# A change to a kernel

A Trainium2 kernel in raw Bass. Each change is traced through the code before it is run; then its result is given, and at the end why.

## The inputs

From the reference program:

~~~python
kernel_name = 'mk_vit_tower_postln_d1_tok_img256_r4_991035'
~~~

The reference program's inputs, by name, type and shape:

~~~text
x: float32 [16, 3, 128, 128]
L0_tok_conv_w: float32 [64, 3, 16, 16]
L0_tok_conv_b: float32 [64]
L0_tok_ln_w: float32 [64]
L0_tok_ln_b: float32 [64]
L0_tok_qkv_w: float32 [192, 64]
L0_tok_qkv_b: float32 [192]
L0_tok_proj_w: float32 [64, 64]
L0_tok_proj_b: float32 [64]
L0_tok_ff_w1: float32 [256, 64]
L0_tok_ff_b1: float32 [256]
L0_tok_ff_w2: float32 [64, 256]
L0_tok_ff_b2: float32 [64]
L0_attn_Wq: float32 [64, 64]
L0_attn_bq: float32 [64]
L0_attn_Wk: float32 [64, 64]
L0_attn_bk: float32 [64]
L0_attn_Wv: float32 [64, 64]
L0_attn_bv: float32 [64]
L0_attn_beta: float32 [2]
L0_ffn_ln1_w: float32 [64]
L0_ffn_ln2_w: float32 [64]
L0_ffn_wq: float32 [64, 64]
L0_ffn_wk: float32 [32, 64]
L0_ffn_wv: float32 [32, 64]
L0_ffn_wo: float32 [64, 64]
L0_ffn_router_w: float32 [8, 64]
L0_ffn_w1: float32 [8, 170, 64]
L0_ffn_w2: float32 [8, 64, 170]
L0_ffn_w3: float32 [8, 170, 64]
~~~

## The kernel

This version passes the check below. Parts that the changes do not touch are left out, as marked.

~~~python
import math
from contextlib import ExitStack
import concourse.bass as bass
from concourse import mybir
ALU = mybir.AluOpType
ACT = mybir.ActivationFunctionType
AX = mybir.AxisListType.X
F32 = mybir.dt.float32
F32R = mybir.dt.float32r
BF16 = mybir.dt.bfloat16
P = 128
B, C, IMG, PATCH = 16, 3, 128, 16
GRID = IMG // PATCH
N = GRID * GRID
D = 64
HALF = 64
COLS = B * N * D // P
HC = COLS // 2
# ... lines 19 to 24 left out
NE, HID = 8, 170
REST = HID - P
PER_REST = P // REST
RESTS = -(-NE // PER_REST)
CH = RESTS + NE
UPBUF = 3
def experts_of(chunk):
    if chunk < RESTS:
        return range(chunk * PER_REST, min((chunk + 1) * PER_REST, NE))
    return range(chunk - RESTS, chunk - RESTS + 1)
DOWN_AT = [D * n for n in range(CH + 1)]
EPS = 1e-5
EPS_RMS = 1e-6
XW = 2 * COLS + D
PAIR = 4 * HC
PACK_A = dict(ident=P, conv_b=1, centring=P, pos=N, ln_w=1, ln_b=1, ln2=1)
PACK_B = dict(ff1=FF, ff1_b=2, ff2=2 * D, ff2_b=1, wq=P, wk=P, wv=P, proj=P, bq=2, bk=1, bv=1, bp=1,
# ... lines 42 to 45 left out
PACK_D = dict(up=2 * CH * P)
PACK_E = dict(down=DOWN_AT[CH])
# ... lines 48 to 56 left out
def build(nc, x0, x1, pack_a, pack_b, pack_c, pack_d, pack_e, out):
    with ExitStack() as ctx:
# ... lines 59 to 61 left out
        def sem(name):
            if name not in made:
                made[name] = ctx.enter_context(nc.semaphore(name))
            return made[name]
        idle_bf = sb("idle_bf", [P, 512], BF16)
        PS = ctx.enter_context(nc.psum_tensor("PS", [P, 8, 512], F32))
# ... lines 68 to 70 left out
        up_w = sb("up_w", [P, 2 * CH * P])
        up_hi = sb("up_hi", [P, 2 * CH * P], F32R)
        up_lo = sb("up_lo", [P, 2 * CH * P], F32R)
        down_w = sb("down_w", [P, DOWN_AT[CH]])
        def a(name):
            return A[:, columns(PACK_A, name)]
        def b(name):
            return Bp[:, columns(PACK_B, name)]
# ... lines 79 to 81 left out
        shared_f = sb("shared_f", [P, 4 * COLS])
        shared_h = sb("shared_h", [P, CH * 2 * COLS])
        x0_sb = shared_x[:, 0:KCH // 2 * (PAIR + 2 * D)].rearrange("q (n c) -> q n c", n=KCH // 2)
        x1_sb = shared_x[:, KCH // 2 * (PAIR + 2 * D):KCH * XW].rearrange("q (n c) -> q n c", n=KCH // 2)
        kf = sb("kf", [P, COLS])
        emb = kf
        means = sb("means", [P, DOWN_AT[CH] // D])
        squares = sb("squares", [P, COLS])
        normed = sb("normed", [P, COLS])
# ... lines 91 to 100 left out
        h0 = sb("h0", [P, COLS])
        hidden = shared_f[:, :].rearrange("q (m s c) -> q m s c", m=2, s=2)
        f1 = sb("f1", [P, COLS])
        h2 = sb("h2", [P, COLS])
        h3 = sb("h3", [P, COLS])
        qf = sb("qf", [P, COLS])
# ... lines 107 to 111 left out
        shifted = sb("shifted", [P, 2, COLS])
        probs = sb("probs", [P, 2, COLS])
        attended = sb("attended", [P, COLS])
        bias = sb("bias", [P, N])
        q2_bias = sb("q2_bias", [P, 1])
        q2 = qf
        k2 = sb("k2", [P, COLS])
        v2 = sb("v2", [P, W8, D + 1])
        s2 = sb("s2", [P, COLS])
        on = s2[:, :].rearrange("q (w d) -> q w d", d=D)
        s2_top = sb("s2_top", [P, W8])
        s2_shift = sb("s2_shift", [P, COLS])
# ... lines 124 to 127 left out
        h4 = sb("h4", [P, COLS])
        h4n = kf
        h4f = h0
        rope = shared_f[:, :].rearrange("q (k c) -> q k c", k=4)
        kr = sb("kr", [P, COLS])
# ... lines 133 to 138 left out
        h5 = f1
        h45 = attended
# ... lines 141 to 145 left out
        gate = shared_f[:, 0:UPBUF * COLS].rearrange("q (k c) -> q k c", k=UPBUF)
        hh = shared_h[:, 0:CH * 2 * COLS].rearrange("q (c s t) -> q c s t", c=CH, s=2)
        small = {k: sb("r_" + k, [P, 8, NE]) for k in
                 ("logits", "shift", "silu_minus", "silu_plus", "over_plus", "minus_exp", "rank1", "below1", "others", "more", "rank2",
                  "below2", "below", "chosen", "weights")}
        few = {k: sb("r_" + k, [P, 8]) for k in
               ("top", "sum", "first_rank", "second", "second_rank", "total", "total_eps", "rtotal")}
        route_parts = sb("route_parts", [P, 4, 4, 2, 2 * NE])
# ... lines 154 to 159 stand in the diff
        total = k2
        h6 = kf
        out_sb = normed
        CONSTS = (1.0, EPS, EPS_RMS, EPS_RMS * EPS, -1.0)
        def const(value):
            n = CONSTS.index(value)
            return consts[:, n:n + 1]
        values_and_centring = Cp[:, columns(PACK_C, "av").start:columns(PACK_C, "centring").stop]
        def two_products(g, k):
            return PS[:, 4 * g + 2, :].rearrange("q (u k c) -> q u k c", u=2, k=2)[:, :, k]
        def tiles(t):
            return t[:, :].rearrange("q (t d) -> q t d", d=D)
        def half(t, g):
            return t[:, g * HC:(g + 1) * HC]
        def vo_part(h2, p, g):
            return vo[HALF * h2:HALF * h2 + HALF, p, 4 * g:4 * g + 4, :, h2, 0:HD]
        def vo3_part(h2, p, g):
            return vo3[HALF * h2:HALF * h2 + HALF, p, 4 * g:4 * g + 4, :, h2, 0:FHD]
# ... lines 178 to 189 stand in the diff
        ROUTE_AT = 6
        ROUTE_TURN = 2 * CH - 2
        CENTRED_BANKS = (6, 7)
        QKV_AT = (((0, 0), (1, 0), (4, 0)), ((1, 0), (5, HC), (5, 0)))
        FFN1_BANKS = (6, 1)
        block = ctx.enter_context(nc.Block())
        @block.sync
        def _(sp):
# ... lines 198 to 203 left out
            sp.dma_start(up_w[:, :], pack_d).then_inc(sem("up_w_loaded"), 16)
# ... lines 205 to 207 left out
            for g in range(2):
                sp.wait_ge(sem("out_normed"), g + 1)
                sp.dma_start(rows[0][:, 2 * g:2 * g + 2], tiles(out_sb).rearrange("q (u s) d -> q u s d", s=2)[:, 2 * g:2 * g + 2, 0])\
# ... lines 211 to 213 left out
        def _(pe):
            mm, tp = nc.tensor.matmul, nc.tensor.transpose
            ident = a("ident")
            def stay_awake(n, bank, cols=512):
                for _ in range(n):
                    mm(PS[:, bank, 0:cols], idle_bf[:, 0:P], idle_bf[:, 0:cols], start=True, stop=True)
            def conv_products(g, n):
                pe.wait_ge(sem(f"x_loaded{g}_{n}"), 16)
                piece = x1_sb if g else x0_sb
                for k in range(2):
                    for s in range(2):
                        m = mm(PS[HALF * s:HALF * s + HALF, 4 + g, 0:HC], x0_sb[:, n, PAIR + k * D:PAIR + (k + 1) * D],
# ... lines 226 to 232 stand in the diff
                    t = mm(PS[:, CENTRED_BANKS[g], (u % 2) * P:(u % 2 + 1) * P], emb[:, u * P:(u + 1) * P], a("centring"),
                           start=True, stop=True)
                t.then_inc(sem("emb_centred"), 1)
            def turn_embedding(g):
                pe.wait_ge(sem("ln0_normed"), g + 1)
                for u in (2 * g, 2 * g + 1):
                    t = tp(PS[:, 4 + g, (u % 2) * P:(u % 2 + 1) * P], normed[:, u * P:(u + 1) * P], ident)
                t.then_inc(sem("emb_turned"), 1)
# ... lines 241 to 252 left out
                        r = slice(HALF * s, HALF * s + HALF)
                        t = mm(PS[r, bank, 0:HC], b("ff2")[:, m * D:(m + 1) * D],
                               hidden[:, m, s, g * HC:(g + 1) * HC], start=(m == 0), stop=(m == 1))
                t.then_inc(sem(name + "_down"), 1)
            def values(src, w, wide, bank, g):
                for u in (2 * g, 2 * g + 1):
                    at = (u % 2) * 2 * wide
                    t = mm(PS[:, bank, at:at + 2 * wide], src[:, u * P:(u + 1) * P], w, start=True, stop=True)
# ... lines 261 to 267 stand in the diff
                values(f1, b("wv"), D, 4 + g, g).then_inc(sem("v1_mm"), 1)
            def scores1(w):
                if w % 4 == 0:
                    pe.wait_ge(sem("q1_act"), w // 4 + 1)
                    pe.wait_ge(sem("k1_act"), w // 4 + 1)
                    pe.wait_ge(sem("k1_dve"), 3 * (w // 4 + 1))
                if w >= 2:
                    pe.wait_ge(sem("att1_shifted"), w - 1)
# ... lines 276 to 301 left out
                               vo[:, of % 2, (w // 2) * 2 + s, ch].rearrange("q e d -> q (e d)"), start=True, stop=True)
                t.then_inc(sem("att1_mixed"), 1)
            def mixed_to_features(name, bank, g):
                pe.wait_ge(sem(name + "_divided"), g + 1)
                for k in range(2):
                    t = tp(PS[:, bank, k * P:(k + 1) * P], s2[:, (2 * g + k) * P:(2 * g + k + 1) * P], ident)
                t.then_inc(sem(name + "_back"), 1)
            def project1(g):
# ... lines 310 to 316 stand in the diff
            conv_products(0, 1)
            stay_awake(1, 3)
            conv_products(0, 2)
            stay_awake(2, 3, 256)
            pe.wait_ge(sem("pack_a_loaded"), 16)
            centre_embedding(0)
            conv_products(1, 0)
            conv_products(1, 1)
# ... lines 325 to 330 left out
            ffn_down("ffn1", 0, FFN1_BANKS[0])
# ... lines 332 to 339 left out
            ffn_down("ffn1", 1, FFN1_BANKS[1])
# ... lines 341 to 375 left out
            for g in range(2):
                pe.wait_ge(sem("q2_act"), g + 1)
                mm(PS[:, 4 * g, 0:HC].rearrange("q (w n) -> q w n", n=N), ident, bias[:, :].unsqueeze(1).to_broadcast([P, 4, N]),
# ... lines 379 to 415 left out
            def turned_pair(g, pair):
                pe.wait_ge(sem("h4f_ready"), g + 1)
                for n, name in enumerate(pair):
                    t = mm(PS[:, 1 + 4 * g + (pair[0] == "fq"), n * HC:(n + 1) * HC], c(name), half(h4f, g), start=True, stop=True)
# ... lines 420 to 459 left out
            def open3(g):
                pe.wait_ge(sem("h4_ready"), g + 1)
                mm(PS[:, 4 * g, 0:HC], ident, half(h4, g), start=True, stop=True, skip_group_check=True)
# ... lines 463 to 516 left out
            for n in range(2 * CH):
                g, ch = n // CH, n % CH
# ... lines 519 to 528 left out
                if n >= UPBUF:
                    pe.wait_ge(sem("hh_ready"), n - UPBUF + 1)
                moving = xf[:, g].rearrange("q s c -> q (s c)")
                for v in range(2):
                    at = (2 * ch + v) * P
                    up = PS[:, UP_BANKS[n % UPBUF][v], :]
                    mm(up, up_hi[:, at:at + P], moving, start=True, stop=False)
                    mm(up, up_lo[:, at:at + P], moving, start=False, stop=True).then_inc(sem("up_mm"), 1)
            def expert_down(e, bank, tok):
                pe.wait_ge(sem("hh_ready"), CH + RESTS + e + 1)
                ch = RESTS + e
                for s in range(2):
                    t = mm(PS[HALF * s:HALF * s + HALF, bank, tok], down_w[:, DOWN_AT[ch]:DOWN_AT[ch] + D], hh[:, ch, s, tok],
# ... lines 542 to 548 stand in the diff
                        t = mm(PS[HALF * s:HALF * s + HALF, REST_BANKS[g], tok], down_w[:, DOWN_AT[ch]:DOWN_AT[ch] + D], hh[:, ch, s, tok],
                               start=(ch == 0), stop=(ch == RESTS - 1))
                t.then_inc(sem("rest_mm"), 1)
            def spread_routes(e):
                rows = slice(4 * NE * (e % 4), 4 * NE * (e % 4 + 1))
                mm(PS[:, SPREAD_BANKS[e], :], pick[rows, e, :], route_rows[rows, :], start=True, stop=True)\
                    .then_inc(sem("routes_spread"), 1)
            def spread_rests(t, group):
                rows = slice(4 * NE * group, 4 * NE * (group + 1))
                mm(PS[0:PER_REST * REST, REST_SPREAD_BANKS[t], :], pick_rest[rows, t, :], route_rows[rows, :], start=True, stop=True)\
                    .then_inc(sem("rests_spread"), 1)
            def turn_total(g):
                pe.wait_ge(sem("total_ready"), g + 1)
                for u in (2 * g, 2 * g + 1):
                    t = tp(PS[:, FINAL_BANKS[g], (u % 2) * P:(u % 2 + 1) * P], total[:, u * P:(u + 1) * P], ident)
                t.then_inc(sem("total_turned"), 1)
# ... lines 565 to 599 stand in the diff
            pe.wait_ge(sem("expert_weighted"), 3)
# ... lines 601 to 606 stand in the diff
            turn_total(1)
        @block.scalar
        def _(act):
            f = nc.scalar.activation
            def bring_table(func):
                f(table_use[:, :], const(1.0), func)
            def roots(name, dst, factor, eps):
                for g in range(2):
                    act.wait_ge(sem(name + "_sq_sum"), g + 1)
                    f(dst[:, 4 * g:4 * g + 4], sq_sums[:, 4 * g:4 * g + 4], ACT.Sqrt, scale=factor, bias=const(eps))\
                        .then_inc(sem(name + "_std"), 1)
            def gelus(name, u_banks, g, between=None):
                act.wait_ge(sem(name + "_up"), g + 1)
                for m in range(2):
                    if m == 1 and between:
                        between()
# ... lines 623 to 635 stand in the diff
            f(std[:, 0:4], sq_sums[:, 0:4], ACT.Sqrt, scale=1.0 / D, bias=const(EPS)).then_inc(sem("ln0_std"), 1)
            bring_table(ACT.Gelu_apprx_tanh)
# ... lines 638 to 644 stand in the diff
                    t = f(q_groups[:, 4 * g:4 * g + 4, h, :], PS[:, QKV_AT[g][0][0], 0:HC].rearrange("q (w n) -> q w n", n=N), ACT.Identity,
                          scale=b("group_mask")[:, h:h + 1], bias=b("bq")[:, h:h + 1])
                t.then_inc(sem("q1_act"), 1)
            def last_slot1(g):
                act.wait_ge(sem("kf_ready"), g + 1)
                f(k_slots[:, 4 * g:4 * g + 4, SLOTS - 1, :], half(kf, g).rearrange("q (w n) -> q w n", n=N), ACT.Copy,
                  scale=b("slot_mask")[:, SLOTS - 1:SLOTS]).then_inc(sem("k1_act"), 1)
            def values1(g):
                act.wait_ge(sem("v1_mm"), g + 1)
                src = PS[HALF:P, 4 + g, 0:HC].rearrange("q (t c e d) -> q t c e d", t=4, c=4, e=2)
                for h2_ in range(2):
                    t = f(vo_part(h2_, 1, g), src[:, :, :, h2_, :], ACT.Copy)
                t.then_inc(sem("v1_act"), 1)
            queries1(0)
            last_slot1(0)
            act.wait_ge(sem("vo_set"), 3)
            values1(0)
# ... lines 662 to 668 stand in the diff
                if w >= 2:
                    act.wait_ge(sem("att1_mixed"), w - 1)
                f(probs[:, w % 2, :], PS[:, w % 2, :], ACT.Exp, scale=scale1).then_inc(sem("att1_probs"), 1)
                if w == 0:
                    queries1(1)
                if w == 1:
                    last_slot1(1)
                if w == 2:
                    values1(1)
            for g in range(2):
                act.wait_ge(sem("att1_back"), g + 1)
                f(half(attended, g), PS[:, g, 0:HC], ACT.Copy).then_inc(sem("att1_ready"), 1)
# ... lines 681 to 683 left out
            for g in range(2):
                act.wait_ge(sem("q2_mm"), g + 1)
                f(half(q2, g), PS[:, 4 * g, 0:HC], ACT.Identity, scale=float(D) ** -0.5, bias=q2_bias[:, :])\
# ... lines 687 to 692 left out
            for g in range(2):
                act.wait_ge(sem("ln1_in"), g + 1)
                f(half(squares, g), half(sum2, g), ACT.Square).then_inc(sem("ln1_squared"), 1)
                at = slice(4 * g, 4 * g + 4)
                act.wait_ge(sem("ln1_sq_sum"), g + 1)
                f(std_rms[:, at], sq_sums[:, at], ACT.Sqrt, scale=(1.0 + EPS_RMS) / D, bias=const(EPS_RMS * EPS))\
                    .then_inc(sem("rms1_std"), 1)
            for g in range(2):
                act.wait_ge(sem("h4_turned"), g + 1)
                f(half(h4f, g), PS[:, 4 * g, 0:HC], ACT.Copy, scale=c("ln1")).then_inc(sem("h4f_ready"), 1)
                if g == 0:
                    bring_table(ACT.Exp)
            for g in range(2):
                act.wait_ge(sem("kr_ready"), g + 1)
                for h in range(2):
                    t = f(k3_heads[:, 4 * g:4 * g + 4, h, :], half(kr, g).rearrange("q (w n) -> q w n", n=N),
                          ACT.Copy, scale=c("fhead_mask")[:, h:h + 1])
                t.then_inc(sem("k3_ready"), 1)
            scale3 = float(FHD) ** -0.5
            def values3(g):
                act.wait_ge(sem("v3_mm"), g + 1)
                for h2_ in range(2):
                    for p in range(2):
                        src = PS[HALF * p:HALF * (p + 1), 3 + 4 * g, 0:P].rearrange(
                            "q (t c d) -> q t c d", t=4, c=FKV)
                        t = f(vo3_part(h2_, p, g), src, ACT.Copy)
# ... lines 719 to 724 left out
            def attended_copy3(g):
                act.wait_ge(sem("att3_back"), g + 1)
                f(half(attended3, g), PS[:, 3 + 4 * g, 0:HC], ACT.Copy).then_inc(sem("att3_ready"), 1)
            def squares3(g):
                act.wait_ge(sem("fo_mm"), g + 1)
                f(half(squares, g), PS[:, 4 * g, 0:HC], ACT.Square, scale=float(D) ** -0.5).then_inc(sem("rms2_squared"), 1)
            def high_part(g):
                act.wait_ge(sem("rms2_normed"), g + 1)
                f(parts[:, 4 * g:4 * g + 4, 0, :].bitcast(F32R), tiles(h5n)[:, 4 * g:4 * g + 4], ACT.Copy)\
                    .then_inc(sem("high_ready"), 1)
            def turned_copy(g):
                act.wait_ge(sem("parts_turned"), g + 1)
                f(xf[:, g, 1, :], PS[:, TURNED_BANKS[1][g], 0:HC], ACT.Copy).then_inc(sem("xf_ready1"), 1)
# ... lines 738 to 751 left out
            for n in range(2 * CH):
                act.wait_ge(sem("up_mm"), 2 * n + 1)
                if n >= UPBUF:
                    act.wait_ge(sem("hh_ready"), n - UPBUF + 1)
                f(gate[:, n % UPBUF, :], PS[:, UP_BANKS[n % UPBUF][0], :], ACT.Silu).then_inc(sem("gated"), 1)
# ... lines 757 to 759 left out
                    turned_copy(1)
                if n == ROUTE_AT + 2:
                    act.wait_ge(sem("logits_read"), 1)
                    f(small["silu_plus"][:, :, :], small["shift"][:, :, :], ACT.Silu, scale=-1.0, bias=const(1.0))\
                        .then_inc(sem("router_silu"), 1)
                if n == ROUTE_AT + 3:
                    f(small["silu_minus"][:, :, :], small["shift"][:, :, :], ACT.Silu, bias=const(-1.0))\
                        .then_inc(sem("router_silu"), 1)
# ... lines 768 to 773 stand in the diff
                    act.wait_ge(sem("expert_weighted"), e - 3)
                f(spread_w[:, e % 4, :], PS[:, SPREAD_BANKS[e], :], ACT.Copy).then_inc(sem("routes_out"), 1)
            for g in range(2):
                if g == 0:
                    bring_table(ACT.Sqrt)
                act.wait_ge(sem("h6_ready"), g + 1)
                f(half(squares, g), half(h6, g), ACT.Square).then_inc(sem("lnf_squared"), 1)
            roots("lnf", std, 1.0 / D, EPS)
            rows = out.rearrange("(s u p) n d -> s (p n) u d", s=2, p=2)
            for g in range(2):
                act.wait_ge(sem("out_normed"), g + 1)
                act.dma_start(rows[1][:, 2 * g:2 * g + 2], tiles(out_sb).rearrange("q (u s) d -> q u s d", s=2)[:, 2 * g:2 * g + 2, 1])\
                    .then_inc(sem("stored"), 16)
# ... lines 787 to 796 stand in the diff
            for h2_ in range(2):
                pool.wait_ge(sem("vo_set"), h2_ + 1)
                g_.memset(vo[HALF * h2_:HALF * h2_ + HALF, :, :, :, h2_, HD:HD + 1], 1.0).then_inc(sem("vo_set"), 1)
            pool.wait_ge(sem("vo_set"), 3)
            g_.memset(vo3[:, :, :, :, :, :], 0.0).then_inc(sem("vo_set"), 1)
            for h2_ in range(2):
                pool.wait_ge(sem("vo_set"), h2_ + 4)
                g_.memset(vo3[HALF * h2_:HALF * h2_ + HALF, :, :, :, h2_, FHD:FHD + 1], 1.0).then_inc(sem("vo_set"), 1)
            pool.wait_ge(sem("vo_set"), 6)
            pool.wait_ge(sem("ln0_sq_sum"), 2)
            g_.tensor_scalar(std[:, 4:8], sq_sums[:, 4:8], 1.0 / D, EPS, ALU.mult, ALU.add).then_inc(sem("variance"), 1)
            pool.wait_ge(sem("variance"), 1)
            g_.tensor_tensor(rstd[:, 4:8], std[:, 4:8], minus_half[:, 4:8], ALU.pow).then_inc(sem("ln0_rstd"), 1)
            pool.wait_ge(sem("pack_a_loaded"), 16)
            pool.wait_ge(sem("pack_c_loaded"), 16)
            g_.tensor_scalar(router_s[:, :], c("router"), a("ln2"), None, ALU.mult).then_inc(sem("router_made"), 1)
            pool.wait_ge(sem("router_made"), 1)
            g_.tensor_copy(router_parts[:, 0], router_s[:, :]).then_inc(sem("router_made"), 1)
            pool.wait_ge(sem("router_made"), 2)
            g_.tensor_tensor(router_parts[:, 1], router_s[:, :], router_parts[:, 0].bitcast(F32),
                             ALU.subtract).then_inc(sem("router_made"), 1)
            g_.tensor_copy(causal_bf[:, :].rearrange("q (t n) -> q t n", t=4),
                           c("causal").unsqueeze(1).to_broadcast([P, 4, 2 * N])).then_inc(sem("masks_made"), 1)
            g_.tensor_copy(ident_bf[:, :], a("ident")).then_inc(sem("masks_made"), 1)
            pool.wait_ge(sem("ln1_sq_sum"), 2)
            g_.tensor_scalar(std[:, :], sq_sums[:, :], 1.0 / D, EPS, ALU.mult, ALU.add).then_inc(sem("variance"), 1)
            pool.wait_ge(sem("variance"), 2)
            g_.tensor_tensor(rstd[:, :], std[:, :], minus_half[:, :], ALU.pow).then_inc(sem("ln1_rstd"), 2)
            for g in range(2):
                pool.wait_ge(sem("rope_q"), g + 1)
                g_.tensor_tensor(half(q3, g), half(rope[:, 2], g), half(rope[:, 3], g), ALU.add).then_inc(sem("q3_ready"), 1)
            for g in range(2):
                at = slice(4 * g, 4 * g + 4)
                pool.wait_ge(sem("rms2_sq_sum"), g + 1)
                g_.tensor_scalar(std_rms[:, at], sq_sums[:, at], EPS_RMS, None, ALU.add).then_inc(sem("variance"), 1)
                pool.wait_ge(sem("variance"), 3 + g)
                g_.tensor_tensor(rstd_rms[:, at], std_rms[:, at], minus_half[:, at], ALU.pow).then_inc(sem("rms2_rstd"), 1)
            g_.tensor_copy(pick_rest[:, :, :].rearrange("k t (n j) -> k (t n) j", n=PER_REST),
                           c("pick_rest").unsqueeze(2).to_broadcast([P, 2 * RESTS * PER_REST, REST]))
            g_.tensor_copy(pick[:, :, :].rearrange("k e (s d) -> k e s d", d=D),
                           c("pick").rearrange("k (e s) -> k e s", s=2).unsqueeze(3).to_broadcast([P, NE, 2, D]))\
                .then_inc(sem("masks_made"), 1)
            def pair(dst, x0, x1, op):
                return g_.tensor_tensor(small[dst][:, :, :], small[x0][:, :, :], x1, op)
# ... lines 841 to 849 left out
            pair("minus_exp", "silu_minus", small["over_plus"][:, :, :], ALU.mult).then_inc(helped, 1)
# ... lines 851 to 853 left out
            pair("below2", "rank2", spread("second_rank"), ALU.subtract).then_inc(helped, 1)
            pool.wait_ge(helped, 4)
            pair("below", "below1", small["below2"][:, :, :], ALU.mult).then_inc(helped, 1)
            pool.wait_ge(routed, 13)
            pair("weights", "chosen", spread("rtotal"), ALU.mult).then_inc(helped, 1)
            routes = small["weights"][:, :, :].rearrange("q (u s) e -> q u (s e)", s=2)
            pool.wait_ge(helped, 6)
            four = routes.unsqueeze(2).to_broadcast([P, 4, 4, 2 * NE])
# ... lines 862 to 867 stand in the diff
            sum_pair(0, 1)
            pool.wait_ge(sem("expert_weighted"), 4)
            sum_pair(2, 3)
            pool.wait_ge(sem("pairs_summed"), 2)
            sum_pair(0, 2)
            pool.wait_ge(sem("pairs_summed"), 3)
            pool.wait_ge(sem("experts_summed"), 1)
            sum_pair(0, 4)
        @block.vector
        def _(ve):
            v = nc.vector
            def block_sums(name, w, n):
                v.reduce_sum(means[:, 0:n], w.rearrange("q (n d) -> q n d", d=D), AX).then_inc(sem(name + "_sum"), 1)
            def less_means(name, w, n):
                blocks = w.rearrange("q (n d) -> q n d", d=D)
                ve.wait_ge(sem(name + "_sum"), 1)
                return v.scalar_tensor_tensor(out=blocks, in0=means[:, 0:n].unsqueeze(2).to_broadcast([P, n, D]),
                                              scalar=-1.0 / D, in1=blocks, op0=ALU.mult, op1=ALU.add)
# ... lines 886 to 888 left out
            def sum_squares(name, g):
                ve.wait_ge(sem(name + "_squared"), g + 1)
                v.reduce_sum(sq_sums[:, 4 * g:4 * g + 4], tiles(squares)[:, 4 * g:4 * g + 4], AX)\
                    .then_inc(sem(name + "_sq_sum"), 1)
            def invert(name, g, dst, src):
                ts = slice(4 * g, 4 * g + 4)
                ve.wait_ge(sem(name + "_std"), g + 1)
                v.reciprocal(dst[:, ts], src[:, ts]).then_inc(sem(name + "_rstd"), 1)
            def scale(name, g, dst, src, by):
                ts = slice(4 * g, 4 * g + 4)
                ve.wait_ge(sem(name + "_rstd"), g + 1)
                return v.tensor_tensor(tiles(dst)[:, ts], tiles(src)[:, ts], by[:, ts].unsqueeze(2).to_broadcast([P, 4, D]),
                                       ALU.mult)
            def normalised0(g):
                ts = slice(4 * g, 4 * g + 4)
                ve.wait_ge(sem("ln0_rstd"), g + 1)
                v.tensor_tensor(tiles(normed)[:, ts], PS[:, CENTRED_BANKS[g], 0:HC].rearrange("q (t d) -> q t d", d=D),
                                rstd[:, ts].unsqueeze(2).to_broadcast([P, 4, D]), ALU.mult).then_inc(sem("ln0_normed"), 1)
            def place0(g):
                ve.wait_ge(sem("emb_turned"), g + 1)
                v.scalar_tensor_tensor(out=half(h0, g).rearrange("q (w n) -> q w n", n=N),
                                       in0=PS[:, 4 + g, 0:HC].rearrange("q (w n) -> q w n", n=N), scalar=a("ln_w"),
                                       in1=pos_b[:, :].unsqueeze(1).to_broadcast([P, W8 // 2, N]),
                                       op0=ALU.mult, op1=ALU.add).then_inc(sem("ffn1_in"), 1)
# ... lines 913 to 916 left out
            def make_bias():
                v.tensor_scalar(q2_bias[:, :], c("abq"), float(D) ** -0.5, None, ALU.mult)
                v.tensor_scalar(bias[:, :], c("cosines")[:, N:2 * N], c("beta")[:, 1:2], None, ALU.mult)\
                    .then_inc(sem("bias_made"), 1)
                ve.wait_ge(sem("bias_made"), 1)
                v.scalar_tensor_tensor(out=bias[:, :], in0=c("cosines")[:, 0:N], scalar=c("beta")[:, 0:1], in1=bias[:, :],
                                       op0=ALU.mult, op1=ALU.add).then_inc(sem("bias_made"), 1)
            def keys1(g):
# ... lines 925 to 928 left out
                v.tensor_scalar(half(kf, g), PS[:, bank, at:at + HC], b("bk"), None, ALU.add).then_inc(sem("kf_ready"), 1)
            def first_slots1(g, slots):
                ve.wait_ge(sem("kf_ready"), g + 1)
                for h in slots:
                    t = v.tensor_scalar(k_slots[:, 4 * g:4 * g + 4, h, :], half(kf, g).rearrange("q (w n) -> q w n", n=N),
                                        b("slot_mask")[:, h:h + 1], None, ALU.mult)
# ... lines 935 to 941 left out
            def shift(name, rows, n):
# ... lines 943 to 946 left out
                v.reduce_max(tops, rows, AX).then_inc(sem(name + "_top"), 1)
# ... lines 948 to 951 left out
            def divide(name, bank, g, heads, size):
# ... lines 953 to 957 left out
                v.tensor_tensor(on[:, 4 * g:4 * g + 4, :].rearrange("q w (h d) -> q w h d", h=heads), mix[:, :, :, 0:size],
                                rec.unsqueeze(3).to_broadcast([P, 4, heads, size]), ALU.mult)\
                    .then_inc(sem(name + "_divided"), 1)
            ve.wait_ge(sem("pack_a_loaded"), 16)
            v.tensor_scalar(pos_b[:, :], a("pos"), a("ln_b"), None, ALU.add).then_inc(sem("pos_b_made"), 1)
            sum_squares("ln0", 0)
            invert("ln0", 0, rstd, std)
# ... lines 965 to 971 stand in the diff
            ve.wait_ge(sem("proj_bv"), 1)
            v.tensor_tensor(proj_bias[:, :], PS[:, 2, 0:1], b("bp"), ALU.add).then_inc(sem("proj_bias_made"), 1)
            normalised0(1)
            keys1(0)
            place0(1)
            first_slots1(0, range(3))
            for w in range(W8):
# ... lines 979 to 996 left out
            v.tensor_scalar(up_hi[:, :], up_w[:, :], a("ln2"), None, ALU.mult).then_inc(sem("up_high"), 1)
# ... lines 998 to 1000 left out
            for g in range(2):
                ve.wait_ge(sem("proj_mm"), g + 1)
                v.scalar_tensor_tensor(out=half(h2, g), in0=PS[:, 2 + g, 0:HC], scalar=proj_bias[:, 0:1],
                                       in1=half(h0, g), op0=ALU.add, op1=ALU.add).then_inc(sem("ffn2_in"), 1)
                up = slice(g * CH * P, (g + 1) * CH * P)
                v.scalar_tensor_tensor(out=up_lo[:, up], in0=up_w[:, up], scalar=a("ln2"), in1=up_hi[:, up].bitcast(F32),
                                       op0=ALU.mult, op1=ALU.subtract).then_inc(sem("up_split"), 1)
            ve.wait_ge(sem("v2_centred"), 2)
            ve.wait_ge(sem("down_w_loaded"), 16)
            block_sums("down", down_w[:, :], DOWN_AT[CH] // D)
            for g in range(2):
                ve.wait_ge(sem("ffn2_down"), g + 1)
                v.scalar_tensor_tensor(out=half(h3, g), in0=PS[:, 6 + g, 0:HC], scalar=b("ff2_b"),
                                       in1=half(h2, g), op0=ALU.add, op1=ALU.add).then_inc(sem("h3_ready"), 1)
            for g in range(2):
                ve.wait_ge(sem("k2_mm"), g + 1)
                v.tensor_scalar(half(k2, g), PS[:, 4 * g + 1, 0:HC], c("abk"), None, ALU.add).then_inc(sem("k2_dve"), 1)
            for g in range(2):
                ts = slice(4 * g, 4 * g + 4)
                rows = PS[:, 4 * g, 0:HC].rearrange("q (w n) -> q w n", n=N)
                ve.wait_ge(sem("att2_scores"), g + 1)
                v.reduce_max(s2_top[:, ts], rows, AX).then_inc(sem("att2_top"), 1)
                ve.wait_ge(sem("att2_top"), g + 1)
                v.tensor_tensor(tiles(s2_shift)[:, ts], rows, s2_top[:, ts].unsqueeze(2).to_broadcast([P, 4, N]),
                                ALU.subtract).then_inc(sem("att2_shifted"), 1)
            for g in range(2):
                ve.wait_ge(sem("v2_mm"), g + 1)
                v.tensor_tensor(v2[:, 4 * g:4 * g + 4, 0:D].rearrange("q (u s) d -> q u s d", s=2),
                                two_products(g, 0).rearrange("q u (s d) -> q u s d", s=2),
                                c("abv").unsqueeze(1).unsqueeze(1).to_broadcast([P, 2, 2, D]), ALU.add).then_inc(sem("v2_ready"), 1)
            def divide2(g):
                ts = slice(4 * g, 4 * g + 4)
                mixed2 = PS[:, 4 * g + 3, 0:4 * (D + 1)].rearrange("q (t d) -> q t d", d=D + 1)
                ve.wait_ge(sem("att2_mixed"), g + 1)
                v.reciprocal(r2[:, ts], mixed2[:, :, D]).then_inc(sem("att2_recip"), 1)
                ve.wait_ge(sem("att2_recip"), g + 1)
                v.tensor_tensor(tiles(o2)[:, ts], mixed2[:, :, 0:D], r2[:, ts].unsqueeze(2).to_broadcast([P, 4, D]),
                                ALU.mult).then_inc(sem("o2_ready"), 1)
            def residual2(g):
                ve.wait_ge(sem("o2_ready"), g + 1)
                v.tensor_tensor(half(sum2, g).rearrange("q (u c) -> q u c", u=2), two_products(g, 1),
                                half(o2, g).rearrange("q (u c) -> q u c", u=2), ALU.add).then_inc(sem("ln1_in"), 1)
# ... lines 1043 to 1055 left out
            for g in range(2):
                cols = slice(g * HC, (g + 1) * HC)
                for n in range(4):
                    ve.wait_ge(sem("qk3_mm"), 2 * g + n // 2 + 1)
                    t = v.tensor_tensor(rope[:, n, cols].rearrange("q (w n) -> q w n", n=N),
                                        PS[:, 1 + 4 * g + n // 2, (n % 2) * HC:(n % 2 + 1) * HC].rearrange(
                                            "q (w n) -> q w n", n=N),
                                        sin if n % 2 else cos, ALU.mult)
                    if n == 1:
                        t.then_inc(sem("rope_k"), 1)
                        ve.wait_ge(sem("rope_k"), g + 1)
                        v.tensor_tensor(half(kr, g), rope[:, 0, cols], rope[:, 1, cols], ALU.add).then_inc(sem("kr_ready"), 1)
# ... lines 1068 to 1071 left out
            def normalised(g):
                ts = slice(4 * g, 4 * g + 4)
                ve.wait_ge(sem("rms2_rstd"), g + 1)
                v.tensor_tensor(tiles(h5n)[:, ts], PS[:, 4 * g, 0:HC].rearrange("q (t d) -> q t d", d=D),
                                rstd_rms[:, ts].unsqueeze(2).to_broadcast([P, 4, D]), ALU.mult).then_inc(sem("rms2_normed"), 1)
            def low_part(g):
                ts = slice(4 * g, 4 * g + 4)
                ve.wait_ge(sem("high_ready"), g + 1)
                v.tensor_tensor(parts[:, ts, 1, :], tiles(h5n)[:, ts], parts[:, ts, 0, :], ALU.subtract)\
# ... lines 1081 to 1084 left out
            def residual(g):
                v.tensor_tensor(half(h45, g), PS[:, 4 * g, 0:HC], half(h4, g), ALU.add).then_inc(sem("h45_ready"), 1)
# ... lines 1087 to 1093 left out
            less_means("down", down_w[:, :], DOWN_AT[CH] // D).then_inc(sem("down_centred"), 1)
# ... lines 1095 to 1108 left out
            def top_of(dst, src):
                return v.reduce_max(few[dst][:, :], small[src][:, :, :], AX)
            def sum_of(dst, src):
                return v.reduce_sum(few[dst][:, :], small[src][:, :, :], AX)
            for n in range(2 * CH):
                g, ch = n // CH, n % CH
                ve.wait_ge(sem("gated"), n + 1)
                ve.wait_ge(sem("up_mm"), 2 * n + 2)
                v.tensor_tensor(hh[:, ch, :, g * HC:(g + 1) * HC], PS[:, UP_BANKS[n % UPBUF][1], :].rearrange("q (s c) -> q s c", s=2),
                                gate[:, n % UPBUF, :].rearrange("q (s c) -> q s c", s=2), ALU.mult).then_inc(sem("hh_ready"), 1)
# ... lines 1119 to 1125 left out
                if n == ROUTE_AT:
                    ve.wait_ge(sem("logits_mm"), 1)
                    v.reduce_sum(small["logits"][:, :, :], logit_parts, AX).then_inc(sem("logits_made"), 1)
# ... lines 1129 to 1131 left out
                if n == ROUTE_AT + 2:
                    ve.wait_ge(sem("logits_read"), 1)
                    v.scalar_tensor_tensor(out=small["rank1"][:, :, :], in0=small["shift"][:, :, :], scalar=0.0, in1=rank,
                                           op0=ALU.is_equal, op1=ALU.mult).then_inc(routed, 1)
# ... lines 1136 to 1141 left out
                if n == ROUTE_AT + 5:
                    ve.wait_ge(helped, 2)
                    v.scalar_tensor_tensor(out=small["others"][:, :, :], in0=small["below1"][:, :, :], scalar=0.0,
                                           in1=small["minus_exp"][:, :, :], op0=ALU.is_lt, op1=ALU.mult).then_inc(routed, 1)
                if n == ROUTE_AT + 6:
                    ve.wait_ge(routed, 5)
                    v.tensor_reduce(few["second"][:, :], small["others"][:, :, :], AX, ALU.min).then_inc(routed, 1)
                if n == ROUTE_AT + 7:
                    ve.wait_ge(helped, 3)
                    v.scalar_tensor_tensor(out=small["rank2"][:, :, :], in0=small["more"][:, :, :], scalar=0.0, in1=rank,
                                           op0=ALU.is_equal, op1=ALU.mult).then_inc(routed, 1)
# ... lines 1153 to 1156 left out
                if n == ROUTE_AT + 9:
                    ve.wait_ge(helped, 5)
                    v.scalar_tensor_tensor(out=small["chosen"][:, :, :], in0=small["below"][:, :, :], scalar=0.0,
                                           in1=small["minus_exp"][:, :, :], op0=ALU.is_equal, op1=ALU.mult).then_inc(routed, 1)
                    ve.wait_ge(routed, 10)
                    sum_of("total", "chosen").then_inc(routed, 1)
                if n == ROUTE_AT + 10:
                    ve.wait_ge(routed, 11)
                    v.scalar_tensor_tensor(out=few["total_eps"][:, :], in0=few["sum"][:, :], scalar=1e-9, in1=few["total"][:, :],
                                           op0=ALU.mult, op1=ALU.add).then_inc(routed, 1)
                    ve.wait_ge(routed, 12)
                    v.reciprocal(few["rtotal"][:, :], few["total_eps"][:, :]).then_inc(routed, 1)
# ... lines 1169 to 1196 stand in the diff
            ve.wait_ge(sem("expert_weighted"), NE)
            v.tensor_tensor(summed[:, :], product[:, 6], product[:, 7], ALU.add).then_inc(sem("experts_summed"), 1)
            ve.wait_ge(sem("experts_summed"), 2)
            ve.wait_ge(sem("pairs_summed"), 4)
            v.tensor_tensor(summed[:, :], summed[:, :], product[:, 0], ALU.add).then_inc(sem("experts_summed"), 1)
            ve.wait_ge(sem("experts_summed"), 3)
            def total_of(g):
                ve.wait_ge(sem("rest_mm"), g + 1)
                v.tensor_tensor(half(total, g), half(PS[:, REST_BANKS[g], :], g), half(summed, g), ALU.add)\
# ... lines 1206 to 1212 stand in the diff
            residual_of(0)
            residual_of(1)
            for g in range(2):
                sum_squares("lnf", g)
            for g in range(2):
                invert("lnf", g, rstd, std)
                ts = slice(4 * g, 4 * g + 4)
                ve.wait_ge(sem("lnf_rstd"), g + 1)
                v.tensor_tensor(tiles(out_sb)[:, ts], tiles(h6)[:, ts],
                                rstd[:, ts].unsqueeze(2).to_broadcast([P, 4, D]), ALU.mult).then_inc(sem("out_normed"), 1)
def layouts(np, t):
# ... lines 1224 to 1246 left out
    pixels = w("x").reshape(2, W8, C, GRID, 2, PATCH // 2, GRID, PATCH).transpose(2, 4, 5, 7, 0, 1, 3, 6).reshape(KCH, P, 2 * COLS)
# ... lines 1248 to 1254 left out
    pack_b = pack(PACK_B, dict(
        ff1=both(w("L0_tok_ff_w1").T), ff1_b=w("L0_tok_ff_b1").reshape(2, P).T,
        ff2=w("L0_tok_ff_w2").T.reshape(2, P, D).transpose(1, 0, 2).reshape(P, 2 * D), ff2_b=col(w("L0_tok_ff_b2")),
# ... lines 1258 to 1290 left out
    up = np.zeros((CH, 2, P, D), np.float32)
    down = np.zeros((P, DOWN_AT[CH]), np.float32)
    w2 = w("L0_ffn_w2").transpose(0, 2, 1)
    for ch in range(CH):
        for n, ex in enumerate(experts_of(ch)):
            rows, part = (slice(n * REST, (n + 1) * REST), slice(P, HID)) if ch < RESTS else (slice(0, P), slice(0, P))
# ... lines 1297 to 1299 left out
    pack_d = np.ascontiguousarray(both(up.reshape(2 * CH * P, D).T))
# ... lines 1301 to 1316 left out
~~~

## The check

Each version is built for the chip and then run in the instruction-level simulator with its race detector on. The run must end, and the outputs must be finite and agree with the reference within bounds. A version can fail by a data race, a semaphore race, a deadlock, NaN or inf, wrong values, a read of memory that it has not written, or a refusal by the build. The simulator fills memory that was never written with NaN and refuses most reads of bytes that still belong to an earlier tile.

## Change 1, to the kernel above

~~~diff
--- before.py
+++ after.py
@@ -154,6 +154,7 @@
         route_rows = sb("route_rows", [P, COLS], F32R)
         pick = sb("pick", [P, NE, P], F32R)
         pick_rest = sb("pick_rest", [P, 2 * RESTS, PER_REST * REST], F32R)
+        rest_spread = (shared_f[:, UPBUF * COLS:(UPBUF + 1) * COLS], up_w[:, 4 * COLS:5 * COLS])
         spread_w = up_w[:, 0:4 * COLS].rearrange("q (k c) -> q k c", k=4)
         product = shared_x[:, 0:NE * COLS].rearrange("q (e c) -> q e c", e=NE)
         summed = s2
@@ -178,12 +179,12 @@
         SCORE_BANKS = (6, 2)
         TURNED_BANKS = ((1, 4), (3, 7))
         UP_BANKS = ((2, 6), (1, 3), (0, 5))
-        DOWN_BANKS = (4, 7, 1, 3, 4, 7, 1, 3)
-        REST_SPREAD_BANKS = (1, 3, 2, 6, 2, 6)
+        DOWN_BANKS = (2, 6, 0, 5, 1, 3, 0, 5)
+        REST_SPREAD_BANKS = (0, 5, 1, 3, 1, 3)
         LOGITS_BANK = 4
         ROUTED_BANK = 7
-        SPREAD_BANKS = (0, 5, 0, 5, 2, 6, 2, 6)
-        FINAL_BANKS = (0, 5)
+        SPREAD_BANKS = (7, 4, 7, 4, 2, 6, 2, 6)
+        FINAL_BANKS = (2, 6)
         REST_BANKS = (4, 7)
         HIGH_AFTER = 1
         PARTS_AT = 5
@@ -226,7 +227,7 @@
                                piece[:, n, (2 * k + s) * HC:(2 * k + s + 1) * HC],
                                start=(n == 0 and k == 0), stop=(n == KCH // 2 - 1 and k == 1))
                 if n == KCH // 2 - 1:
-                    m.then_inc(sem(f"conv_summed{g}"), 1)
+                    m.then_inc(sem("conv_summed"), 1)
             def centre_embedding(g):
                 pe.wait_ge(sem(f"emb_ready{g}"), 1)
                 for u in (2 * g, 2 * g + 1):
@@ -261,7 +262,7 @@
                 return t
             def queries_keys1(g):
                 (q_bank, q_at), (k_bank, k_at), _ = QKV_AT[g]
-                pe.wait_ge(sem(f"f1_ready{g}"), 1)
+                pe.wait_ge(sem("f1_ready"), g + 1)
                 mm(PS[:, q_bank, q_at:q_at + HC], b("wq"), half(f1, g), start=True, stop=True).then_inc(sem("q1_mm"), 1)
                 mm(PS[:, k_bank, k_at:k_at + HC], b("wk"), half(f1, g), start=True, stop=True).then_inc(sem("k1_mm"), 1)
             def values1(g):
@@ -310,7 +311,7 @@
                 pe.wait_ge(sem("att1_ready"), g + 1)
                 mm(PS[:, 2 + g, 0:HC], b("proj"), half(attended, g),
                    start=True, stop=True).then_inc(sem("proj_mm"), 1)
-            pe.wait_ge(sem("idle_made"), 1)
+            pe.wait_ge(sem("set_up"), 1)
             stay_awake(7, 3)
             conv_products(0, 0)
             stay_awake(1, 3)
@@ -542,7 +543,6 @@
                            start=True, stop=True)
                 t.then_inc(sem("down_mm"), 1)
             def rests_down(g):
-                pe.wait_ge(sem("expert_weighted"), 5 + g)
                 tok = slice(g * HC, (g + 1) * HC)
                 for ch in range(RESTS):
                     for s in range(2):
@@ -565,35 +565,34 @@
             pe.wait_ge(sem("route_rows_made"), 1)
             pe.wait_ge(sem("masks_made"), 3)
             pe.wait_ge(sem("hh_ready"), 2 * CH - 2)
-            spread_rests(0, 0)
-            spread_rests(1, 1)
-            pe.wait_ge(sem("hh_ready"), 2 * CH - 1)
+            spread_rests(4, 0)
+            spread_rests(5, 1)
             spread_routes(0)
             spread_routes(1)
+            pe.wait_ge(sem("hh_ready"), 2 * CH - 1)
+            spread_rests(0, 2)
+            spread_rests(1, 3)
             pe.wait_ge(sem("down_centred"), 1)
             every = slice(0, COLS)
+            pe.wait_ge(sem("hh_ready"), 2 * CH)
             expert_down(0, DOWN_BANKS[0], every)
-            pe.wait_ge(sem("hh_ready"), 2 * CH)
-            spread_rests(2, 2)
-            spread_rests(3, 3)
+            pe.wait_ge(sem("rests_out"), 2)
+            spread_rests(2, 0)
+            spread_rests(3, 1)
             expert_down(1, DOWN_BANKS[1], every)
-            pe.wait_ge(sem("rest_weighted"), 1)
-            expert_down(2, DOWN_BANKS[2], every)
             pe.wait_ge(sem("routes_out"), 2)
             spread_routes(2)
             spread_routes(3)
-            pe.wait_ge(sem("rest_weighted"), 4)
-            spread_rests(4, 0)
-            spread_rests(5, 1)
+            pe.wait_ge(sem("rest_weighted"), 1)
+            expert_down(2, DOWN_BANKS[2], every)
+            pe.wait_ge(sem("rest_weighted"), 2)
             expert_down(3, DOWN_BANKS[3], every)
-            pe.wait_ge(sem("expert_weighted"), 1)
-            expert_down(4, DOWN_BANKS[4], every)
-            pe.wait_ge(sem("rest_weighted"), 6)
+            pe.wait_ge(sem("expert_weighted"), 2)
             spread_routes(4)
             spread_routes(5)
-            pe.wait_ge(sem("expert_weighted"), 2)
+            pe.wait_ge(sem("rest_weighted"), 4)
+            expert_down(4, DOWN_BANKS[4], every)
             expert_down(5, DOWN_BANKS[5], every)
-            pe.wait_ge(sem("routes_out"), 4)
             pe.wait_ge(sem("routes_out"), 6)
             spread_routes(6)
             spread_routes(7)
@@ -601,6 +600,7 @@
             expert_down(6, DOWN_BANKS[6], every)
             pe.wait_ge(sem("expert_weighted"), 4)
             expert_down(7, DOWN_BANKS[7], every)
+            pe.wait_ge(sem("rests_weighted"), 2)
             rests_down(0)
             rests_down(1)
             turn_total(0)
@@ -623,13 +623,13 @@
                     f(hidden[:, m, :, g * HC:(g + 1) * HC],
                       PS[:, u_banks[g]:u_banks[g] + 2, m * HC:(m + 1) * HC],
                       ACT.Gelu_apprx_tanh, bias=b("ff1_b")[:, m:m + 1]).then_inc(sem(name + "_gelu"), 1)
-            act.wait_ge(sem("consts_made"), 1)
+            act.wait_ge(sem("set_up"), 2)
             bring_table(ACT.Sqrt)
             def squares0(g):
                 act.wait_ge(sem("emb_centred"), g + 1)
                 f(half(squares, g), PS[:, CENTRED_BANKS[g], 0:HC], ACT.Square).then_inc(sem("ln0_squared"), 1)
             act.wait_ge(sem("pack_a_loaded"), 16)
-            act.wait_ge(sem("conv_summed0"), 1)
+            act.wait_ge(sem("conv_summed"), 1)
             f(half(emb, 0), PS[:, 4, 0:HC], ACT.Identity, bias=a("conv_b")).then_inc(sem("emb_ready0"), 1)
             squares0(0)
             act.wait_ge(sem("ln0_sq_sum"), 1)
@@ -638,7 +638,7 @@
             act.wait_ge(sem("pack_b_loaded"), 16)
             gelus("ffn1", (0, 2), 0, lambda: squares0(1))
             act.wait_ge(sem("ffn1_down"), 1)
-            f(half(f1, 0), PS[:, FFN1_BANKS[0], 0:HC], ACT.Identity, bias=b("ff2_b")).then_inc(sem("f1_ready0"), 1)
+            f(half(f1, 0), PS[:, FFN1_BANKS[0], 0:HC], ACT.Identity, bias=b("ff2_b")).then_inc(sem("f1_ready"), 1)
             def queries1(g):
                 act.wait_ge(sem("q1_mm"), g + 1)
                 for h in range(2):
@@ -662,7 +662,7 @@
             gelus("ffn1", (0, 2), 1)
             bring_table(ACT.Exp)
             act.wait_ge(sem("ffn1_down"), 2)
-            f(half(f1, 1), PS[:, FFN1_BANKS[1], 0:HC], ACT.Identity, bias=b("ff2_b")).then_inc(sem("f1_ready1"), 1)
+            f(half(f1, 1), PS[:, FFN1_BANKS[1], 0:HC], ACT.Identity, bias=b("ff2_b")).then_inc(sem("f1_ready"), 1)
             scale1 = float(HD) ** -0.5
             for w in range(W8):
                 act.wait_ge(sem("att1_turned"), w + 1)
@@ -768,6 +768,10 @@
                 if n == ROUTE_TURN - 1:
                     act.wait_ge(sem("routes_turned"), 1)
                     f(route_rows[:, :], PS[:, ROUTED_BANK, :], ACT.Copy).then_inc(sem("route_rows_made"), 1)
+            for t in (4, 5):
+                used = REST * len(experts_of(t // 2))
+                act.wait_ge(sem("rests_spread"), t - 3)
+                f(rest_spread[t - 4][0:used], PS[0:used, REST_SPREAD_BANKS[t], :], ACT.Copy).then_inc(sem("rests_out"), 1)
             for e in range(NE):
                 act.wait_ge(sem("routes_spread"), e + 1)
                 if e >= 4:
@@ -787,10 +791,10 @@
         @block.gpsimd
         def _(pool):
             g_ = nc.gpsimd
-            g_.memset(idle_bf[:, :], 0.0).then_inc(sem("idle_made"), 1)
+            g_.memset(idle_bf[:, :], 0.0).then_inc(sem("set_up"), 1)
             for n, value in enumerate(CONSTS):
                 t = g_.memset(consts[:, n:n + 1], value)
-            t.then_inc(sem("consts_made"), 1)
+            t.then_inc(sem("set_up"), 1)
             g_.memset(minus_half[:, :], -0.5)
             g_.memset(v2[:, :, D:D + 1], 1.0)
             g_.memset(vo[:, :, :, :, :, :], 0.0).then_inc(sem("vo_set"), 1)
@@ -862,6 +866,11 @@
             g_.tensor_copy(route_parts[:, :, :, 0, :].bitcast(F32R), four).then_inc(helped, 1)
             pool.wait_ge(helped, 7)
             g_.tensor_tensor(route_parts[:, :, :, 1, :], four, route_parts[:, :, :, 0, :], ALU.subtract).then_inc(sem("route_split"), 1)
+            for t in (4, 5):
+                used = REST * len(experts_of(t // 2))
+                pool.wait_ge(sem("rests_out"), t - 3)
+                g_.tensor_tensor(hh[0:used, t // 2, t % 2, :], hh[0:used, t // 2, t % 2, :], rest_spread[t - 4][0:used], ALU.mult)\
+                    .then_inc(sem("rests_weighted"), 1)
             def sum_pair(dst, other):
                 g_.tensor_tensor(product[:, dst], product[:, dst], product[:, other], ALU.add).then_inc(sem("pairs_summed"), 1)
             pool.wait_ge(sem("expert_weighted"), 2)
@@ -965,7 +974,7 @@
             normalised0(0)
             ve.wait_ge(sem("pos_b_made"), 1)
             place0(0)
-            ve.wait_ge(sem("conv_summed1"), 1)
+            ve.wait_ge(sem("conv_summed"), 2)
             v.tensor_scalar(half(emb, 1), PS[:, 5, 0:HC], a("conv_b"), None, ALU.add).then_inc(sem("emb_ready1"), 1)
             sum_squares("ln0", 1)
             ve.wait_ge(sem("pack_b_loaded"), 16)
@@ -1169,28 +1178,28 @@
                 if n in (ROUTE_AT + 11, ROUTE_AT + 12):
                     g = n - ROUTE_AT - 11
                     ts = slice(4 * g, 4 * g + 4)
-                    v.reduce_sum(means[:, ts], tiles(h45)[:, ts], AX).then_inc(sem("h45_sum"), 1)
+                    v.reduce_sum(means[:, ts], tiles(h45)[:, ts], AX).then_inc(sem("h45_step"), 1)
                 if n in (ROUTE_AT + 13, ROUTE_AT + 14):
                     g = n - ROUTE_AT - 13
                     ts = slice(4 * g, 4 * g + 4)
-                    ve.wait_ge(sem("h45_sum"), g + 1)
+                    ve.wait_ge(sem("h45_step"), g + 1)
                     v.scalar_tensor_tensor(out=tiles(h45)[:, ts], in0=means[:, ts].unsqueeze(2).to_broadcast([P, 4, D]),
-                                           scalar=-1.0 / D, in1=tiles(h45)[:, ts], op0=ALU.mult, op1=ALU.add).then_inc(sem("h45_centred"), 1)
+                                           scalar=-1.0 / D, in1=tiles(h45)[:, ts], op0=ALU.mult, op1=ALU.add).then_inc(sem("h45_step"), 1)
             def weight_rest(t):
                 used = REST * len(experts_of(t // 2))
-                ve.wait_ge(sem("rests_spread"), t + 1)
+                ve.wait_ge(sem("rests_spread"), t + 3)
                 v.tensor_tensor(hh[0:used, t // 2, t % 2, :], PS[0:used, REST_SPREAD_BANKS[t], :], hh[0:used, t // 2, t % 2, :], ALU.mult)\
                     .then_inc(sem("rest_weighted"), 1)
-            for t in range(4):
-                weight_rest(t)
+            weight_rest(0)
+            weight_rest(1)
             for e in range(NE):
                 ve.wait_ge(sem("down_mm"), e + 1)
                 ve.wait_ge(sem("routes_out"), e + 1)
                 v.tensor_tensor(product[:, e], PS[:, DOWN_BANKS[e], :], spread_w[:, e % 4], ALU.mult)\
                     .then_inc(sem("expert_weighted"), 1)
-                if e == 1:
-                    weight_rest(4)
-                    weight_rest(5)
+                if e == 0:
+                    weight_rest(2)
+                    weight_rest(3)
                 if e == 5:
                     ve.wait_ge(sem("expert_weighted"), 6)
                     v.tensor_tensor(product[:, 4], product[:, 4], product[:, 5], ALU.add).then_inc(sem("experts_summed"), 1)
@@ -1206,7 +1215,7 @@
                     .then_inc(sem("total_ready"), 1)
             def residual_of(g):
                 ve.wait_ge(sem("total_turned"), g + 1)
-                ve.wait_ge(sem("h45_centred"), g + 1)
+                ve.wait_ge(sem("h45_step"), g + 3)
                 v.tensor_tensor(half(h6, g), PS[:, FINAL_BANKS[g], 0:HC], half(h45, g), ALU.add).then_inc(sem("h6_ready"), 1)
             total_of(0)
             total_of(1)
~~~

### Trace

1. Hunks in order.
- New `rest_spread`: slot 3 of `shared_f` (columns 1536:2048, COLS = 512) and `up_w[:, 2048:2560]`.
- New banks: DOWN (2,6,0,5,1,3,0,5), REST_SPREAD (0,5,1,3,1,3), SPREAD (7,4,7,4,2,6,2,6), FINAL (2,6).
- `conv_summed{g}`, `f1_ready{g}`, `idle_made`/`consts_made` and `h45_sum`/`h45_centred` each merge into one semaphore.
- `rests_down` loses its `expert_weighted` wait.
- The PE tail is reordered and `rests_weighted >= 2` stands before `rests_down`.
- ACT gains two copies PSUM to `rest_spread` (`rests_out`).
- Pool gains two multiplies of `hh` by `rest_spread` (`rests_weighted`).
- DVE `weight_rest` waits `t + 3` and covers t = 0..3 only.

2. Numbers. REST = 42, PER_REST = 3, RESTS = 3, CH = 11, 2·CH = 22. Trip n uses `UP_BANKS[n % 3]`: n=19 banks (1,3), n=20 banks (0,5), n=21 banks (2,6). Bank contents of trip n are fully read when `hh_ready` reaches n+1, since the DVE product waits `gated >= n+1`. So banks 1,3 are free at 20, banks 0,5 at 21, banks 2,6 at 22.

3. Start of the PE tail. After `hh_ready >= 20`: `spread_rests(4, 0)` writes `REST_SPREAD_BANKS[4]` = 1 and `spread_rests(5, 1)` bank 3; both are free at 20. `spread_routes(0)` writes bank 7, which ACT read into `route_rows`; `route_rows_made >= 1` precedes it. `spread_routes(1)` writes bank 4, the logits bank, read by DVE at n = 6, ahead of increments up to `hh_ready` 20 on the same FIFO queue. After `hh_ready >= 21`: rests 0, 1 go to banks 0, 5. After 22: `expert_down(0)` goes to bank 2. Each write follows the last reader of its bank.

4. Counts of `rests_spread`. PE order of t is 4, 5, 0, 1, 2, 3, giving values 1..6; the Trainium skill page "TensorE: Matmul & The Clock Gate" states that matmuls start and end in program order. ACT waits `t - 3` = 1, 2 for t = 4, 5. DVE waits `t + 3` = 3, 4, 5, 6 for t = 0..3. All match the producer intended.

5. Middle of the tail, bank by bank.
- Rests 2, 3 into banks 1, 3: ACT read them for t = 4, 5; `rests_out >= 2` is waited first.
- `expert_down(1)` into bank 6: free at `hh_ready` 22, already waited.
- Routes 2, 3 into 7, 4: `routes_out >= 2` covers the copies of e = 0, 1.
- `expert_down(2)` into 0 after `rest_weighted >= 1`; `expert_down(3)` into 5 after 2. DVE order is t = 0, 1, 2, 3.
- Routes 4, 5 into 2, 6 after `expert_weighted >= 2` (products of e = 0, 1).
- `expert_down(4)`, `(5)` into 1, 3 after `rest_weighted >= 4`.
- Routes 6, 7 into 2, 6 after `routes_out >= 6`.
- `expert_down(6)` into 0 after `expert_weighted >= 3`; `(7)` into 5 after 4.
Every reuse has its wait.

6. Does `rests_down` still need the removed wait? It writes banks 4, 7, which now hold routes 2, 3 instead of expert outputs; their reader is ACT, covered by `routes_out >= 6`. It reads `hh` chunks 0, 1, written by DVE (`rest_weighted >= 4`), and chunk 2, written by Pool (`rests_weighted >= 2`). `turn_total` writes banks 2, 6, last read by ACT for e = 6, 7; `total_ready` follows `expert_weighted >= 8`, and product 7 waited `routes_out >= 8`. The removed wait leaves no gap.

7. Can the waits form a cycle? DVE: `weight_rest(0,1)` need `rests_spread` 4, reached once `hh_ready` is 21. Product 0 needs `down_mm` 1 and `routes_out` 1; ACT does its two rest copies (`rests_spread` 1, 2), then routes 0. `weight_rest(2,3)` need 6, which needs `rests_out` 2, already given. Product 1 needs `expert_down(1)`, next on PE. PE's `expert_weighted >= 2` is then met, products 2, 3 have `down_mm` 3, 4 and `routes_out` 3, 4. ACT e = 4..7 waits `expert_weighted` 1..4; e = 5 needs 2, so `routes_out` 6 arrives. The new ACT copies come after the loop, so `route_rows_made` (n = 19) precedes them; Pool's new waits come after `route_split`. No cycle.

8. `rest_spread` bytes. `gate` uses `shared_f` columns 0:1536, so slot 3 is disjoint from it. Slot 3 earlier held `rope[:, 3]`, read by Pool for `q3_ready`, upstream of attention 3 and so of `rests_spread`. `up_w` is 22·128 = 2816 wide, so 2048:2560 is in bounds and apart from `spread_w` (0:2048). Its last reader is the DVE `up_lo` split, issued long before the `hh_ready` increments PE waits on. For t = 4, 5 the chunk is 2, `experts_of(2)` = 6, 7, used = 84; ACT writes 84 partitions and Pool reads the same 84; PE wrote 126. Nothing unwritten is read.

9. Pool's multiply. All operands are SBUF fp32, starting at partition 0, shape [84, 512]; no PSUM operand. `hh` chunk 2 was written at n = 2 and 13; the chain is `hh_ready >= 20`, PE, `rests_spread`, ACT, `rests_out`. Neighbours on Pool touch `route_parts` and `product`, and the two multiplies use different `s`. No unordered access.

10. Merged semaphores with one producer each. `conv_summed`: PE does g = 0 before g = 1; ACT waits 1, DVE waits 2. `f1_ready`: two ACT increments in order on a FIFO queue; the second waits `ffn1_down` 2. `h45_step`: sums at n = 17, 18 give 1, 2; centring at n = 19, 20 waits 1, 2 and gives 3, 4; `residual_of` waits 3, 4. Increment 3 comes after a wait for 1 only, but the DVE queue is in order, so values map to single instructions.

11. `set_up`: can the constants' increment meet PE's wait for 1? Both increments come from Pool: the `idle_bf` memset, then the last constant memset, with no wait between. The Trainium skill page "GPSIMD Engine Reference" warns that consecutive Pool instructions are no barrier between cores; each core does take instructions in order, and completion needs all eight cores with writes drained. The second memset therefore cannot be complete on all cores before each has passed the first. Value 1 is the `idle_bf` memset, value 2 both; the page does not state completion order outright, so a small doubt remains.

12. Weighing. Banks, counts, new buffers and operands all close on printed lines, and no cycle appears. The riskiest new access is Pool's in-place write of `hh` chunk 2, closed by `pool.wait_ge(sem("rests_out"), t - 3)` before it and `pe.wait_ge(sem("rests_weighted"), 2)` after it. The residual doubt is a semaphore race on `set_up` or `h45_step`. The version is expected to pass.

Verdict before the run: it passes the check (chance of passing: 82 in 100).

### Result

The version passed the check. It also gave the right result on a Trainium2 chip.

## Why change 1 passed

A near version failed with a data race:

~~~text
PsumBankConflict: PSUM bank conflict (core 0): PE WRITE(PS) and the earlier Activation READ(PS) both use PSUM bank 2, partitions 0-31, and nothing orders them: the earlier instruction is Activation instruction #99 and engine PE is only synchronized with Activation instructions through #98.
Prior Instruction I-977 : ACT Activation wait:S[hh_ready]>=19 out=[dt.float32@shared_f_set:[[2048, 128], [1, 512]]] in=[dt.float32@PS_set+1024:[[4096, 128], [1, 512]], 0, 1, 0] func=ActivationFunctionType.Silu  update:S[gated]++1
[cut]
~~~

From that version to this one:

~~~diff
--- before.py
+++ after.py
@@ -575,9 +575,9 @@
             pe.wait_ge(sem("down_centred"), 1)
             every = slice(0, COLS)
+            pe.wait_ge(sem("hh_ready"), 2 * CH)
             expert_down(0, DOWN_BANKS[0], every)
             pe.wait_ge(sem("rests_out"), 2)
             spread_rests(2, 0)
             spread_rests(3, 1)
-            pe.wait_ge(sem("hh_ready"), 2 * CH)
             expert_down(1, DOWN_BANKS[1], every)
             pe.wait_ge(sem("routes_out"), 2)
~~~

The change moves `DOWN_BANKS[0]` from bank 4 to bank 2. Bank 2 is `UP_BANKS[0][0]`, used by the last trip of the up loop (n = 21, 21 % 3 = 0), where ACT's `ACT.Silu` reads it. The line that keeps this right is `pe.wait_ge(sem("hh_ready"), 2 * CH)` ahead of `expert_down(0, DOWN_BANKS[0], every)`. Value 22 comes from the DVE product of trip 21, which itself waits `gated >= 22`, so the Silu read has ended before PE writes.

In the near version that wait stood below, before `expert_down(1, ...)`. Expert 0 then had only `hh_ready >= 2 * CH - 1` = 21 and its own `CH + RESTS + e + 1` = 15, neither of which covers trip 21. The message names that reader: I-977, a Silu with `wait:S[hh_ready]>=19` (n - UPBUF + 1 for n = 21) on bank 2, with PE synchronized only through #98. The message is cut before it names the PE write, but only `expert_down(0)` fits: it is the first write to bank 2 after trip 21, and the `rests_out >= 2` wait that follows it puts every later PE write behind ACT's copies, which come after that Silu. In the earlier kernel expert 0 also ran before this wait, but wrote bank 4, which the last trip of the up loop does not use.

The rule comes from the message and from the Trainium skill page "PSUM — Partial Sum Buffer": two engines on one bank and quadrant need a semaphore between them.

The trace in hindsight. Steps 2 and 3 decided it: banks 2, 6 are free only at `hh_ready` 22, and "After 22: `expert_down(0)` goes to bank 2" is the wait the near version lacked. Step 12 named Pool's write of `hh` chunk 2 as riskiest; the near version shows bank 2 was the tight spot. Step 8's chain from `rope[:, 3]` through attention 3 rested partly on left-out lines. The pass settles that the race detector accepts the merged `set_up` and `h45_step` semaphores; Pool's completion order on the chip (step 11) is supported by the correct result on the chip.

To carry over. When a change reassigns PSUM banks for matmuls that follow a loop rotating through banks, work out which trip last reads each new bank and check that a wait reaching that trip's count stands before the first write, not after it.
